# A change to a kernel

A Trainium2 kernel in raw Bass. Each change is traced through the code before it is run; then its result is given, and at the end why.

## The inputs

From the reference program:

~~~python
kernel_name = 'mk_gnn_resnorm_d4_gnn_r32_ef7bf1'
~~~

The reference program's inputs, by name, type and shape:

~~~text
x: float32 [3125, 64]
src: int32 [103125]
dst: int32 [103125]
edge_attr_32: float32 [103125, 32]
edge_type_16: int32 [103125]
edge_weight1: float32 [103125, 1]
L1_gnn_q1_w: float32 [64, 64]
L1_gnn_q1_b: float32 [64]
L1_gnn_k1_w: float32 [64, 64]
L1_gnn_k1_b: float32 [64]
L1_gnn_v1_w: float32 [64, 64]
L1_gnn_v1_b: float32 [64]
L1_gnn_e1_w: float32 [32, 64]
L1_gnn_s1_w: float32 [64, 64]
L1_gnn_s1_b: float32 [64]
L1_gnn_q2_w: float32 [64, 64]
L1_gnn_q2_b: float32 [64]
L1_gnn_k2_w: float32 [64, 64]
L1_gnn_k2_b: float32 [64]
L1_gnn_v2_w: float32 [64, 64]
L1_gnn_v2_b: float32 [64]
L1_gnn_e2_w: float32 [32, 64]
L1_gnn_s2_w: float32 [64, 64]
L1_gnn_s2_b: float32 [64]
L1_gnn_skip_w: float32 [128, 64]
L1_gnn_skip_b: float32 [64]
L2_gnn_weight: float32 [16, 64, 64]
L3_gnn_W1: float32 [3, 128, 64]
L3_gnn_b1: float32 [3, 64]
L3_gnn_W2: float32 [3, 64, 64]
L3_gnn_b2: float32 [3, 64]
~~~

## The kernel

This version passes the check below. Parts that the changes do not touch are left out, as marked.

~~~python
from contextlib import ExitStack
import numpy as np
import concourse.bass as bass
from concourse import mybir
N, D, E, DE, R = 3125, 64, 103125, 32, 16
P = 128
TC = 4
EC = TC * P
C = -(-E // EC)
C += C % 2
CH = C // 2
T = C * TC
# ... lines 13 to 17 left out
TB = -(-T // P)
UA = 2 * 4
GC = UA // 2
GT = GC * TC
# ... lines 22 to 27 stand in the diff
GROUPS = [(b, min(GB, NB - b)) for b in range(0, NB, GB)]
G = len(GROUPS)
KA = D + DE + 1
U = 4
V = 2
BIG = 1e38
EPS = 1e-5
def gnn_kernel(nc, src, typ, wgt, dst_row, dst_prev, dst_tile, first, edge_t, x, W, out):
    f32, i32, bf16, f8 = mybir.dt.float32, mybir.dt.int32, mybir.dt.bfloat16, mybir.dt.float8e4
    u8 = mybir.dt.uint8
    ALU, ACT, AX = mybir.AluOpType, mybir.ActivationFunctionType, mybir.AxisListType
    SUM, ATT, REL, MAX = "sum", "att", "rel", "max"
    ROUNDS = [SUM, ATT, ATT, REL, MAX, MAX, MAX]
    NR = len(ROUNDS)
    def dram(name, shape, dt):
        return nc.dram_tensor(name, shape, dt).ap()
    srcs = [dram(f"src_table{r}", (NP * R if k == REL else NP, D), f32) for r, k in enumerate(ROUNDS)]
    width = [{ATT: KA, MAX: D}.get(k, 0) for k in ROUNDS]
    dsts = [dram(f"dst_table{r}", (NT, 3 * w), bf16) if w else None for r, w in enumerate(width)]
    onehots = dram("onehots", (C, P, EC), u8)
# ... lines 48 to 53 stand in the diff
        def sb(name, shape, dt=f32):
            return ctx.enter_context(nc.sbuf_tensor(name, shape, dt))
        def sem(name):
            return ctx.enter_context(nc.semaphore(name))
        ps = ctx.enter_context(nc.psum_tensor("ps", [P, 8, EC], f32))
# ... lines 59 to 80 left out
        src_i = sb("src_i", [P, T], i32)
# ... lines 82 to 115 left out
        idx = sb("idx", [P, U, 2 * TC], i32)
# ... lines 117 to 120 left out
        xe_a = edges_a[:, 0:UA * TC * KA].rearrange("p (u f) -> p u f", u=UA)
        idx_a = idx[:, :, :].rearrange("p u (h t) -> p (u h) t", h=2)
        sel = sb("sel", [P, U, 3 * EC], f8)
        win_sb = sb("win_sb", [P, U * 2 * TC * 3 * D // 2])
        win = win_sb[:, :].bitcast(bf16).rearrange("p (u f) -> p u f", u=U)
# ... lines 126 to 131 stand in the diff
        pen = sb("pen", [P, V, EC])
# ... lines 133 to 139 stand in the diff
        pens_sb = sb("pens_sb", [GT, NS, PF])
        tile_max = sb("tile_max", [GT, P])
# ... lines 142 to 148 stand in the diff
        run_in = sb("run_in", [1, GT])
# ... lines 150 to 162 stand in the diff
        chain_ps = ps[:, 4, :]
        score_t, first_ps, last_ps = chain_ps[0:GT, 0:P], chain_ps[0:1, P:P + GT], chain_ps[0:1, P + GT:P + 2 * GT]
        run_t = chain_ps[0:GT, P + 2 * GT:P + 2 * GT + 1]
        kept_ps = ps[0:KA, 5, 0:GT]
        weight_ps = ps[:, 5, GT:2 * GT]
# ... lines 168 to 174 left out
        zeros_stored = sem("zeros_stored")
        first_loaded = sem("first_loaded")
# ... lines 177 to 182 stand in the diff
        ids_turned = sem("ids_turned")
        ones_set = sem("ones_set")
# ... lines 185 to 231 left out
        kept = {}
        def shared(name, per_round):
            s_, before = kept.get(name) or (sem(name), 0)
            kept[name] = (s_, before + per_round)
            return Signal(s_, before)
        class Round:
            def __init__(self, r, kind):
# ... lines 239 to 245 stand in the diff
                self.hb_ready = shared("hb_ready", C_)
                if kind in (SUM, REL):
                    self.batch_ready = [shared(f"batch_ready_{h}", 16 * (1 + (kind == SUM)) * len(range(h * U, C, 2 * U)))
# ... lines 249 to 254 left out
                if kind == MAX:
                    self.pen_ready = shared("pen_ready", C_)
                    self.relu_ready = shared("relu_ready", C_)
                    self.lifted = shared("lifted", C_)
                if kind == ATT:
                    self.query_ready = shared("query_ready", C)
# ... lines 261 to 267 stand in the diff
                    self.seg_ready = shared("seg_ready", NG)
                    self.ends_turned = shared("ends_turned", NG)
                    self.run_carried = shared("run_carried", (NG - 1) // NS)
# ... lines 271 to 274 left out
                    self.kept_out = shared("kept_out", NG)
                    self.ref_ready = shared("ref_ready", NG)
# ... lines 277 to 287 stand in the diff
                    each = 2 if kind == MAX else 1
                    self.rows_ready = [shared(f"rows_ready_{s_}", 64 * each * len(range(s_, C_, U))) for s_ in range(U)]
                if kind == MAX:
# ... lines 291 to 297 stand in the diff
        rounds = [Round(r, k) for r, k in enumerate(ROUNDS)]
        def wait(eng, *pairs):
            found = []
            for s, value in pairs:
                if isinstance(value, int) and value <= 0:
                    continue
                if isinstance(s, Signal):
                    s, value = s.sem, value + s.before
                found.append((s, value if isinstance(value, int) else eng.to_reg(value)))
            if not all(isinstance(value, int) for _, value in found):
                eng.wait_ge(pool_pre, PRE_POOL)
            for s, value in found:
                eng.wait_ge(s, value)
        def sources_stored(q):
            if q.kind == REL:
                return [(q.src_stored[s], 16 * ((NB - s + V - 1) // V)) for s in range(V)]
            return [(q.src_stored[0], 16 * (G if q.r else 1))]
        def tables_stored(q):
            return sources_stored(q) + [(x, 16 * ((G - s + V - 1) // V)) for s, x in enumerate(q.dst_stored)]
        def chunks(eng, C, *stages, ring=U):
            lags = [lag for lag, _ in stages]
            head = max(lags) + ring
            def step(t, s, n):
                for lag, body in stages:
                    if not isinstance(t, int) or 0 <= t - lag < C:
                        body(t - lag, (s - lag) % ring, n + (s - lag) // ring)
            for t in range(head):
                step(t, t % ring, t // ring)
            loops = (C - head) // ring
            with eng.Fori(0, loops) as i:
                for k in range(head, head + ring):
                    step(ring * i + k, k % ring, i + k // ring)
            for t in range(head + loops * ring, C + max(lags)):
                step(t, t % ring, t // ring)
        def batch(c, s):
# ... lines 333 to 335 left out
            return s // U, m, slice(c, c + m) if isinstance(c, int) else bass.ds(c, m)
        def group(c, s, n):
# ... lines 338 to 345 stand in the diff
            return q.dve, PLACE[q.r]["dve"][g, name]
        def act_did(q, g, name):
# ... lines 348 to 352 left out
        def one(c):
            return slice(c, c + 1) if isinstance(c, int) else bass.ds(c, 1)
# ... lines 355 to 721 left out
        def _(sp):
# ... lines 723 to 770 left out
            sp.wait_ge(flags_made, 2)
            tile_flags = flags.rearrange("c (j e) -> (c j) e", e=P)
            sp.dma_start(tile_flags[0:whole * P, :].rearrange("(b p) e -> p b e", p=P),
# ... lines 774 to 779 stand in the diff
            sp.dma_start(pens[0:whole * P, :].rearrange("(b p) f -> p b f", p=P), tile_pens[:, 0:whole, :])\
                .then_inc(pens_stored, 16)
            sp.dma_start(pens[whole * P:T, :], tile_pens[0:T - whole * P, whole, :]).then_inc(pens_stored, 16)
            for q in rounds:
                r, k = q.r, q.kind
                kw = KA if k == ATT else D
                table = states[1] if k == ATT else states[0]
                def fetch_batch(c, s, n):
                    if not batch(c, s):
                        return
                    h, m, of = batch(c, s)
# ... lines 791 to 796 left out
                    wait(sp, (q.st_ready, c - U))
# ... lines 798 to 800 left out
                def fetch_edges(c, s, n):
                    wait(sp, (edge_turned, c - U + 1))
                    sp.dma_start(edge_in[:, s % U, :], edge_t[:, cols(c, EC)]).then_inc(edge_loaded[s % U], 16)
                def store_edges(c, s, n):
                    wait(sp, (edge_copied, c + 1))
                    sp.dma_start(edge_rows[cols(c, EC), :].rearrange("(j p) f -> p j f", p=P),
                                 edge_out[:, s % U, :].rearrange("p (j f) -> p j f", f=DE)).then_inc(edge_stored[s % U], 16)
                def fetch_near(c, s, n):
# ... lines 809 to 838 stand in the diff
                                 onehots.rearrange("(h c) p e -> c p h e", h=2)[one(c)]
                                 .rearrange("a p h e -> (a p) h e")).then_inc(q.in_ready[s].sem, 16)
                    for h in range(2):
                        sp.dma_start(sel[h * D:h * D + D, s, 2 * EC:].bitcast(u8),
                                     flags[one(c + h * CH)].to_broadcast([D, EC])).then_inc(q.in_ready[s].sem, 16)
                    fetch_windows(sp, q, c, s, 0)
                def store_onehots(c, s, n):
                    if not batch(c, s):
                        return
                    h, m, of = batch(c, s)
# ... lines 849 to 853 left out
                else:
                    if r == 1:
                        for h in range(2):
# ... lines 857 to 862 stand in the diff
                if k == SUM:
                    chunks(sp, q.steps, (0, fetch_batch), (0, fetch_edges), (3, store_edges), (U + 2, store_onehots),
                           ring=2 * U)
# ... lines 866 to 874 left out
        def _(pool):
# ... lines 876 to 899 left out
            for q in rounds:
                def gather(c, s, n):
                    wait(pool, *sources_stored(q), (q.idx_ready, c + 1), (q.turned, c - U + 1))
                    for j in range(q.per_step * TC):
                        pool.indirect_dma_start(rows[:, s, j * D:(j + 1) * D], None, srcs[q.r],
# ... lines 905 to 911 stand in the diff
                            .then_inc(q.rows_ready[s].sem, 16)
                if q.kind == ATT:
# ... lines 914 to 916 left out
                kw = KA if q.kind == ATT else D
                each, most, least = 16 * q.per_step, -(-q.steps // U), q.steps // U
                pool.wait_ge(ends_made, ENDS_MADE)
                for g, (b0, nb) in enumerate(GROUPS):
                    if g < G - 1 and q.r > 1:
# ... lines 922 to 930 stand in the diff
                            .then_inc(agg_ready[g], 16)
        @block.scalar
        def _(act):
            act.wait_ge(pool_pre, PRE_POOL)
            for l in range(2):
                act.wait_ge(pe_pre, 2 * l + 2)
                nc.scalar.activation(wqT[l][:, :], bank(0, l)[0:D, 0:D + 1], ACT.Copy).then_inc(act_pre, 1)
                nc.scalar.activation(wkebT[l][:, :], bank(0, l)[0:D, P:P + KA], ACT.Copy).then_inc(act_pre, 1)
            act.wait_ge(pe_pre, 6)
            for l in range(2):
                nc.scalar.activation(wquery[l][:, :], bank(1, l)[0:D + 1, 0:KA], ACT.Copy).then_inc(act_pre, 1)
            act.wait_ge(dve_pre, PRE_DEG)
            nc.scalar.activation(deg[:, :], deg[:, :], ACT.Sqrt).then_inc(act_pre, 1)
            for q in rounds:
                k = q.kind
                kw = KA if k == ATT else D
                def indices(c, s, n):
# ... lines 948 to 950 left out
                    wait(act, (q.rows_ready[s], 64 * q.per_step * n))
                    src_idx = rel_i if k == REL else src_i
                    if k == MAX:
                        nc.scalar.activation(idx[:, s, :].rearrange("p (j h) -> p h j", h=2),
                                             src_i[:, :].rearrange("p (h t) -> p h t", h=2)[:, :, cols(c, TC)],
                                             ACT.Copy).then_inc(q.idx_ready.sem, 1)
                        return
                    nc.scalar.activation(idx[:, s, 0:TC], src_idx[:, cols(c, TC)], ACT.Copy).then_inc(q.idx_ready.sem, 1)
                def penalty(c, s, n):
                    wait(act, (q.in_ready[s], 16 * (2 * TC + 3) * (n + 1)), (q.st_ready, c - V + 1))
                    nc.scalar.activation(pen[:, s % V, :], sel[:, s, 2 * EC:], ACT.Copy, scale=BIG, bias=-BIG)\
# ... lines 962 to 982 stand in the diff
                def kept(c, s, n):
                    if not group(c, s, n):
                        return
                    g, gs_, m = group(c, s, n)
# ... lines 987 to 994 stand in the diff
                    g, gs_, m = group(c, s, n)
# ... lines 996 to 1019 stand in the diff
                                         bias=b1[:, q.r - 4:q.r - 3]).then_inc(q.relu_ready.sem, 1)
# ... lines 1021 to 1026 stand in the diff
                                 hb[:, v, 0:TC * kw].rearrange("p (j f) -> p j f", f=kw))\
                        .then_inc(q.st_stored[v].sem, 16)
                def fetch_second(c, s, n):
                    wait(act, (q.turned, c - U + 1))
                    fetch_windows(act, q, c, s, 1)
                def store_pair(c, s, n):
                    wait(act, (q.hb_ready, c + 1))
                    of = hb[:, s, :].rearrange("p (j h f) -> p j h f", h=2, f=D)
                    for h in range(2):
# ... lines 1036 to 1042 stand in the diff
                        for h in range(2):
                            act.wait_ge(sel_stored[h], 16 * len(range(h * U, C, 2 * U)))
# ... lines 1045 to 1053 left out
        def _(pe):
# ... lines 1055 to 1073 left out
            for q in rounds:
# ... lines 1075 to 1082 left out
                def turn(c, s, n):
                    made = [(q.weighted, c + 1)] if k == REL else []
                    wait(pe, (q.rows_ready[s], 64 * (n + 1)), *made, (q.st_ready, c - V + 1))
                    for j in range(TC):
                        last = nc.tensor.matmul(bank(TURNED, s)[0:D, j * P:(j + 1) * P], rows[:, s, j * D:(j + 1) * D],
                                                ident[:, :], is_transpose=True, start=True, stop=True)
                    last.then_inc(q.turned.sem, 1)
                def turn_pair(c, s, n):
                    wait(pe, (q.rows_ready[s], 128 * (n + 1)), (q.in_ready[s], 16 * (2 * TC + 3) * (n + 1)),
                         (q.relu_ready, c - V + 1))
                    for j in range(TC):
# ... lines 1094 to 1096 left out
                        for h in range(2):
                            for i in range(3):
                                last = nc.tensor.matmul(bank(TURNED, s)[h * D:h * D + D, at_j],
                                                        win_pair(s, j, h)[:, i * D:(i + 1) * D],
                                                        sel[:, s, h * EC + j * P:h * EC + (j + 1) * P],
                                                        start=False, stop=i == 2)
# ... lines 1103 to 1112 stand in the diff
                    if not group(c, s, n):
                        return
                    g, gs_, m = group(c, s, n)
                    wait(pe, (q.scored, c + 1), (q.diff_ready, g))
                    nc.tensor.matmul(score_t[0:m, :], score[:, gs_, 0:m], ident[:, :], is_transpose=True,
                                     start=True, stop=True).then_inc(q.score_turned.sem, 1)
                def turn_ends(c, s, n):
                    if not group(c, s, n):
                        return
                    g, gs_, m = group(c, s, n)
                    wait(pe, (q.seg_ready, g + 1), (q.run_ready, 4 * g))
                    for o, e in ((first_ps, 0), (last_ps, P - 1)):
                        last = nc.tensor.matmul(o[:, 0:m], seg_max[0:m, e:e + 1], ident[0:m, 0:m],
                                                is_transpose=True, start=True, stop=True)
                    last.then_inc(q.ends_turned.sem, 1)
                def turn_run(c, s, n):
                    if not group(c, s, n):
                        return
                    g, gs_, m = group(c, s, n)
                    wait(pe, (q.run_ready, 4 * g + 3), (q.ref_ready, g))
                    nc.tensor.matmul(run_t[0:m, :], run_in[:, 0:m], ident[0:1, 0:1], is_transpose=True,
                                     start=True, stop=True).then_inc(q.run_turned.sem, 1)
                def spread_kept(c, s, n):
# ... lines 1136 to 1142 stand in the diff
                    if not group(c, s, n):
                        return
                    g, gs_, m = group(c, s, n)
                    wait(pe, (q.weight_ready, g + 1), (q.kept_out, g + 1))
                    nc.tensor.matmul(weight_ps[:, 0:m], weight_t[0:m, :], ident[0:m, 0:m],
                                     is_transpose=True, start=True, stop=True).then_inc(q.weight_turned.sem, 1)
                def turn_weighted(c, s, n):
                    wait(pe, (q.weighted, c + 1), (q.st_ready, c - V + 1))
                    for j in range(TC):
                        last = nc.tensor.matmul(bank(QUERY, s)[0:KA, j * P:(j + 1) * P],
                                                weighted[:, s % V, j * KA:(j + 1) * KA], ident[:, :],
                                                is_transpose=True, start=True, stop=True)
                    last.then_inc(q.turned.sem, 1)
                def lift(c, s, n):
                    wait(pe, (q.relu_ready, c + 1), (q.st_ready, c - V + 1))
                    nc.tensor.matmul(bank(QUERY, s), w2[:, q.r - 4, :], xe[:, s, :],
                                     start=True, stop=True).then_inc(q.lifted.sem, 1)
                def back(c, s, n):
                    wait(pe, (q.st_ready, c + 1), (q.hb_ready, c - V + 1))
                    w = P if k == MAX else kw
                    for j in range(TC):
                        last = nc.tensor.matmul(bank(BACK, s)[:, j * w:(j + 1) * w],
                                                st[0:w, s % V, j * P:(j + 1) * P], ident[0:w, 0:w],
# ... lines 1166 to 1173 stand in the diff
                    chunks(pe, q.steps, *[(0, turn_edges)] * (k == SUM), (0, turn), (1, back))
                if k == MAX:
# ... lines 1176 to 1180 left out
        def _(dve):
# ... lines 1182 to 1268 left out
            nc.vector.tensor_copy(tile_last[0:T - whole * P, whole:whole + 1].unsqueeze(2),
                                  tile_dst[0:T - whole * P, whole:whole + 1, P - 1:P]).then_inc(rows_set, 1)
# ... lines 1271 to 1277 left out
                                        ALU.is_equal).then_inc(pens_made, 1)
            dve.wait_ge(pens_made, 6)
# ... lines 1280 to 1285 stand in the diff
            dve.wait_ge(rows_set, 3)
            nc.vector.tensor_tensor(row_pen[:, 1, 1:T], first_f[0:1, 1:T], last_row[:, 0:T - 1], ALU.is_equal)\
# ... lines 1288 to 1290 left out
            nc.vector.tensor_tensor(row_pen[:, 0, :], row_pen[:, 0, :], row_pen[:, 1, :], ALU.mult).then_inc(rows_set, 1)
            dve.wait_ge(rows_set, 6)
            nc.vector.tensor_scalar(row_pen[:, :, :], row_pen[:, :, :], BIG, -BIG, ALU.mult, ALU.add).then_inc(rows_set, 1)
            for q in rounds:
                k = q.kind
                kw = KA if k == ATT else D
                def scan(c, s, d0, d1, op0, op1):
                    wait(dve, (q.back, c - V + 1), (q.st_ready, c))
                    first_one = isinstance(c, int) and c == 0
                    w = P if k == MAX else kw
                    init = (0.0 if op1 == ALU.add else -BIG) if first_one else st[0:w, (s - 1) % V, EC - 1:EC]
                    nc.vector.tensor_tensor_scan(st[0:w, s % V, :], d0, d1, init, op0, op1).then_inc(q.st_ready.sem, 1)
# ... lines 1303 to 1310 left out
                def step_plain(c, s, n):
                    if k == SUM:
                        make_onehots(c, s, n)
                    if k == REL:
                        wait(dve, (q.rows_ready[s % U], 64 * (2 * n + s // U + 1)))
                        weighted = rows[:, s % U, 0:TC * D].rearrange("p (j f) -> p j f", f=D)
                        nc.vector.tensor_tensor(weighted, weighted,
                                                wgt_sb[:, cols(c, TC)].unsqueeze(2).to_broadcast([P, TC, D]),
                                                ALU.mult).then_inc(q.weighted.sem, 1)
                        wait(dve, (q.batch_ready[s // U], 16 * (n + 1)))
                    if k == MAX:
                        wait(dve, (q.lifted, c + 1), (q.pen_ready, c + 1))
                        scan(c, s, pen[:, s % V, :], bank(QUERY, s), ALU.add, ALU.max)
                    else:
# ... lines 1325 to 1332 stand in the diff
                    o = (s % GC) * TC
                    nc.vector.reduce_sum(score[:, s // GC, o:o + TC], prod[:, :].rearrange("p (j f) -> p j f", f=KA),
                                         axis=AX.X).then_inc(q.scored.sem, 1)
                def segments(c, s, n):
                    if not group(c, s, n):
                        return
                    g, gs_, m = group(c, s, n)
                    wait(dve, (q.score_turned, g + 1), (q.pens_ready[gs_], 16 * (n + 1)), (q.seg_ready, g))
                    nc.vector.tensor_tensor_scan(tile_max[0:m, :], pens_sb[0:m, gs_, P:2 * P], score_t[0:m, :], -BIG,
                                                 ALU.add, ALU.max).then_inc(q.scanned.sem, 1)
# ... lines 1343 to 1345 left out
                def running(c, s, n):
# ... lines 1347 to 1367 left out
                def differences(c, s, n):
                    if not group(c, s, n):
                        return
                    g, gs_, m = group(c, s, n)
                    wait(dve, (q.run_turned, g + 1), (q.diff_ready, g))
                    nc.vector.scalar_tensor_tensor(ref[0:m, :], pens_sb[0:m, gs_, 0:P], run_t[0:m, :], seg_max[0:m, :],
                                                   ALU.add, ALU.max).then_inc(q.ref_ready.sem, 1)
                    wait(dve, (q.ref_ready, g + 1), (q.weight_turned, g))
# ... lines 1376 to 1383 stand in the diff
                    nc.vector.memset(run[:, 0:1], -BIG).then_inc(ones_set, 1)
# ... lines 1385 to 1391 stand in the diff
                    wait(dve, (q.st_ready, q.steps))
                    nc.vector.tensor_copy(ended[:, :], st[0:D, (q.steps - 1) % V, EC - 1:EC].to_broadcast([D, P]))\
# ... lines 1394 to 1436 left out
~~~

## The check

Each version is built for the chip and then run in the instruction-level simulator with its race detector on. The run must end, and the outputs must be finite and agree with the reference within bounds. A version can fail by a data race, a semaphore race, a deadlock, NaN or inf, wrong values, a read of memory that it has not written, or a refusal by the build. The simulator fills memory that was never written with NaN and refuses most reads of bytes that still belong to an earlier tile. The race detector takes semaphore waits and drains, with what follows from them, as order. Queue order serves between TensorE's matmuls and transposes, except in the row-tile case below; on another engine it does not order a compute instruction's write after an earlier compute instruction's read, whatever the distance. It also counts as data races, when nothing orders them, two engines on one PSUM bank and 32-partition quadrant, reads included; two matmuls from different row tiles of one tiling mode into one bank and quadrant; and two Pool instructions in which different Q7 cores both read or both write the same 16 partitions, the cores being counted from each operand's start partition. A wait on an engine's compute instruction covers its earlier compute instructions. Most reads of SBUF or PSUM bytes last written under another tensor's name are refused, padding included.

## Change 1, to the kernel above

~~~diff
--- before.py
+++ after.py
@@ -22,6 +22,7 @@
 NG = -(-C // GC)
 NS = 2
 LW = GC + 1
+LATE_GROUP = (-C) % GC
 B = 4
 PF = 2 * P + 1
 GB = 4
@@ -48,6 +49,7 @@
     pens = dram("pens", (T, PF), f32)
     edge_rows = dram("edge_rows", (EP, DE), f32)
     flags = dram("flags", (C, EC), u8)
+    carries = dram("carries", (C, EC), f32)
     states = [dram("states_sum", (EP, D), f32), dram("states_att", (EP, KA), f32)]
     ctx = ExitStack()
     with ctx:
@@ -126,6 +128,8 @@
         edge_in = win_sb[0:DE, 0:U * EC].rearrange("p (u e) -> p u e", u=U)
         edge_out = win_sb[:, U * EC:U * EC + U * TC * DE].rearrange("p (u e) -> p u e", u=U)
         dst_b = sb("dst_b", [P, 2 * U, EC], i32)
+        decay = dst_b[0:KA, :, :].bitcast(f32).rearrange("p (g u) e -> p g u e", g=NS)
+        sel_a = sel[:, :, :].rearrange("p u e -> p (u e)")[:, 0:UA * EC].rearrange("p (u e) -> p u e", u=UA)
         tile_same = sb("tile_same", [P, TB, P], f8)
         near = edges_a[0:D, U * EC:U * EC + U * EC // 2].bitcast(f8)\
             .rearrange("p (u e) -> p u e", u=2 * U)
@@ -133,7 +137,6 @@
         tile_dst = pen[:, :, :].rearrange("p v e -> p (v e)")[:, 0:TB * P].bitcast(i32).rearrange("p (b e) -> p b e", b=TB)
         tile_prev = split3[:, :, :].rearrange("p v f -> p (v f)")[:, 0:2 * TB * P].bitcast(i32)\
             .rearrange("p (b e) -> p b e", b=TB)
-        decay = sb("decay", [KA, V, EC])
         prod = sb("prod", [P, TC * KA])
         weighted = sb("weighted", [P, V, TC * KA])
         score = sb("score", [P, NS, GT])
@@ -142,7 +145,6 @@
         seg_max = sb("seg_max", [GT, P])
         ref = sb("ref", [GT, P])
         weight_t = sb("weight_t", [GT, P])
-        weight = sb("weight", [P, NS, GT])
         row_pen = sb("row_pen", [1, 2, T])
         row_pens = sb("row_pens", [1, NS, 2, GT])
         run = sb("run", [1, 1 + NS * GT])
@@ -150,13 +152,14 @@
         run_ref = sb("run_ref", [1, GT])
         run_diff = sb("run_diff", [1, GT])
         kept_row = sb("kept_row", [1, GT])
-        kept_part = sb("kept_part", [KA, NS, GT])
         ones_row = sb("ones_row", [1, P])
         tile_last = sb("tile_last", [P, TB])
         last_row = sb("last_row", [1, T])
         tile_pens = rel_rows[:, :, :].rearrange("p v f -> p (v f)")[:, 0:TB * PF].rearrange("p (b f) -> p b f", b=TB)
         st = sb("st", [P, V, EC])
         hb = sb("hb", [P, U, EC])
+        hb_a = hb[:, :, :].rearrange("p u e -> p (u e)")[:, 0:U * TC * KA].rearrange("p (u f) -> p u f", u=U)
+        tile_carry = hb[:, 2:4, :].rearrange("p u e -> p (u e)")[:, 0:TB * P].rearrange("p (b e) -> p b e", b=TB)
         def bank(n, s):
             return ps[:, V * n + s % V, :]
         TURNED, QUERY, SCORE, BACK = range(4)
@@ -177,6 +180,8 @@
         tiles_loaded = sem("tiles_loaded")
         flags_made = sem("flags_made")
         flags_stored = sem("flags_stored")
+        carries_made = sem("carries_made")
+        carries_stored = sem("carries_stored")
         pens_made = sem("pens_made")
         pens_stored = sem("pens_stored")
         rows_set = sem("rows_set")
@@ -239,7 +244,7 @@
                 self.r, self.kind = r, kind
                 self.steps = CH if kind == MAX else C
                 C_ = self.steps
-                self.idx_ready = shared("idx_ready", C_)
+                self.idx_ready = shared("idx_ready", NG if kind == ATT else C_)
                 self.turned = shared("turned", C_)
                 self.st_ready = shared("st_ready", C_)
                 self.back = shared("back", C_)
@@ -261,7 +266,6 @@
                     self.prod_ready = shared("prod_ready", C)
                     self.scored = shared("scored", C)
                     self.weighted = shared("weighted_rows", C)
-                    self.decay_ready = shared("decay_ready", 2 * C)
                     self.row_pens_ready = shared("row_pens_ready", NG)
                     self.score_turned = shared("score_turned", NG)
                     self.scanned = shared("scanned", NG)
@@ -277,11 +281,11 @@
                     self.diff_ready = shared("diff_ready", NG)
                     self.weight_ready = shared("weight_ready", NG)
                     self.weight_turned = shared("weight_turned", NG)
-                    self.weight_out = shared("weight_out", NG)
                 if kind == ATT:
                     self.rows_ready = [shared(f"rows_ready_a{s_}", 16 * TC * len(range(s_, C, UA))) for s_ in range(UA)]
-                    self.edge_ready = [shared(f"edge_ready_a{s_}", 16 * len(range(s_, C, UA))) for s_ in range(UA)]
-                    self.in_ready = [shared(f"in_ready_a{s_}", 16 * (TC + 1) * len(range(s_, C, U))) for s_ in range(U)]
+                    self.edge_ready = [shared(f"edge_ready_a{s_}", 16 * len(range(2 * s_, C, UA))) for s_ in range(UA // 2)]
+                    self.in_ready = [shared(f"in_ready_a{s_}", 16 * TC * len(range(s_, C, U))) for s_ in range(U)]
+                    self.sel_ready = [shared(f"sel_ready_a{s_}", 16 * len(range(s_, NG, NS))) for s_ in range(NS)]
                     self.pens_ready = [shared(f"pens_ready_{s_}", 16 * len(range(s_, NG, NS))) for s_ in range(NS)]
                     self.near_ready = [shared(f"near_ready_{s_}", 16 * len(range(s_, NG, NS))) for s_ in range(NS)]
                 else:
@@ -291,7 +295,8 @@
                     self.in_ready = [shared(f"in_ready_{s_}", 16 * (2 * TC + 3) * len(range(s_, C_, U))) for s_ in range(U)]
                 uses = [(C_ - s_ + U - 1) // U for s_ in range(U)]
                 self.per_step = 2 if kind == MAX else 1
-                self.st_stored = [shared(f"st_stored_{s_}", 16 * self.per_step * uses[s_]) for s_ in range(U)]
+                self.pairs = range(1, U, 2) if kind == ATT else range(U)
+                self.st_stored = {s_: shared(f"st_stored_{s_}", 16 * self.per_step * uses[s_]) for s_ in self.pairs}
                 self.src_stored = [sem(f"src_stored_{r}_{s_}") for s_ in range(V if kind == REL else 1)]
                 self.dst_stored = [sem(f"dst_stored_{r}_{s_}") for s_ in range(V if width[r] else 0)]
                 self.dve, self.act, self.pe = (shared(f"node_{e}", len(PLACE[r][e])) for e in ("dve", "act", "pe"))
@@ -338,8 +343,8 @@
             if s % GC != GC - 1 and not (isinstance(c, int) and c == C - 1):
                 return None
             return n * NS + s // GC, s // GC, (s % GC + 1) * TC
-        def near_att(v, h):
-            return sel[0:KA, v, (1 + h) * EC:(2 + h) * EC]
+        def of_chunks(c, m, k=1):
+            return slice(c * k, (c + m) * k) if isinstance(c, int) else bass.ds(c * k, m * k)
         def cols(c, k=1):
             return slice(c * k, c * k + k) if isinstance(c, int) else bass.ds(c * k, k)
         def dve_did(q, g, name):
@@ -774,6 +779,11 @@
                          tile_same[:, 0:whole, :].bitcast(u8)).then_inc(flags_stored, 16)
             sp.dma_start(tile_flags[whole * P:T, :], tile_same[0:T - whole * P, whole, :].bitcast(u8))\
                 .then_inc(flags_stored, 16)
+            sp.wait_ge(carries_made, 2)
+            tile_rows = carries.rearrange("c (j e) -> (c j) e", e=P)
+            sp.dma_start(tile_rows[0:whole * P, :].rearrange("(b p) e -> p b e", p=P), tile_carry[:, 0:whole, :])\
+                .then_inc(carries_stored, 16)
+            sp.dma_start(tile_rows[whole * P:T, :], tile_carry[0:T - whole * P, whole, :]).then_inc(carries_stored, 16)
             sp.wait_ge(dve_pre, PRE_SCALED)
             sp.dma_start(srcs[0].rearrange("(b p) f -> p b f", p=P), zn[:, :, :]).then_inc(rounds[0].src_stored[0], 16)
             sp.wait_ge(pens_made, 8)
@@ -809,30 +819,30 @@
                     if s % GC:
                         return
                     gs_, m = s // GC, min(GC, C - c) if isinstance(c, int) else GC
-                    of = slice(c, c + m) if isinstance(c, int) else bass.ds(c, m)
-                    wait(sp, (q.decay_ready, 2 * (c - GC)))
-                    sp.dma_start(sel[:, 0:m, (1 + gs_) * EC:(2 + gs_) * EC].bitcast(u8),
-                                 flags[of, :].rearrange("(o u) e -> o u e", o=1).to_broadcast([P, m, EC]))\
+                    wait(sp, (q.st_ready, c - GC))
+                    sp.dma_start(decay[:, gs_, 0:m, :].rearrange("p u e -> p (u e)"),
+                                 carries[of_chunks(c, m), :].rearrange("(o u) e -> o (u e)", o=1).to_broadcast([KA, m * EC]))\
                         .then_inc(q.near_ready[gs_].sem, 16)
                 def fetch_att(c, s, n):
                     v = s % U
                     if s % GC == 0:
                         gs_, m = s // GC, min(GC, C - c) if isinstance(c, int) else GC
-                        tiles_of = slice(c * TC, (c + m) * TC) if isinstance(c, int) else bass.ds(c * TC, m * TC)
                         wait(sp, (q.ref_ready, n * NS + gs_ - NS + 1))
-                        sp.dma_start(pens_sb[0:m * TC, gs_, :], pens[tiles_of, :]).then_inc(q.pens_ready[gs_].sem, 16)
+                        sp.dma_start(pens_sb[0:m * TC, gs_, :], pens[of_chunks(c, m, TC), :]).then_inc(q.pens_ready[gs_].sem, 16)
                     wait(sp, (q.query_ready, c - U + 1))
-                    sp.dma_start(sel[:, v, 0:EC].bitcast(u8), onehots[one(c)].rearrange("a p e -> (a p) e"))\
-                        .then_inc(q.in_ready[v].sem, 16)
+                    if s % GC == 0:
+                        sp.dma_start(sel_a[:, s:s + m, :].bitcast(u8), onehots[of_chunks(c, m)].rearrange("u p e -> p u e"))\
+                            .then_inc(q.sel_ready[gs_].sem, 16)
                     _, begins = nc.values_load_multi_w_load_instructions(
                         first_i[0:1, cols(c, TC)], engines=[mybir.EngineType.SP],
                         skip_runtime_bounds_check_because="setup puts every edge's node in [0, N] and pads with N")
                     for j in range(TC):
                         sp.dma_start(win_att(v, j), dsts[r][bass.ds(begins[j], P), :]).then_inc(q.in_ready[v].sem, 16)
-                    wait(sp, (q.weighted, c - UA + 1))
-                    sp.dma_start(xe_a[:, s, :].rearrange("p (j f) -> p j f", f=KA)[:, :, D:D + DE],
-                                 edge_rows[cols(c, EC), :].rearrange("(j p) f -> p j f", p=P))\
-                        .then_inc(q.edge_ready[s].sem, 16)
+                    if s % 2 == 0:
+                        wait(sp, (q.weighted, c - UA + 2))
+                        sp.dma_start(xe_a[:, s:s + 2, :].rearrange("p u (j f) -> p (u j) f", f=KA)[:, :, D:D + DE],
+                                     edge_rows[of_chunks(c, 2, EC), :].rearrange("(k p) f -> p k f", p=P))\
+                            .then_inc(q.edge_ready[s // 2].sem, 16)
                 def fetch_pair(c, s, n):
                     wait(sp, (q.pen_ready, c - U + 1), (q.turned, c - U + 1))
                     sp.dma_start(sel[:, s, 0:2 * EC].bitcast(u8).rearrange("p (h e) -> p h e", h=2),
@@ -857,6 +867,7 @@
                             sp.wait_ge(sel_stored[h], 16 * len(range(h * U, C, 2 * U)))
                         sp.wait_ge(zeros_stored, 16 * sum(w > 0 for w in width))
                         sp.wait_ge(pens_stored, 32)
+                        sp.wait_ge(carries_stored, 32)
                         for s in range(U):
                             sp.wait_ge(edge_stored[s], 16 * len(range(s, C, U)))
                     wait(sp, *tables_stored(q))
@@ -905,7 +916,7 @@
                                                 bass.IndirectOffsetOnAxis(ap=idx[:, s, j:j + 1], axis=0))\
                             .then_inc(q.rows_ready[s].sem, 16)
                 def gather_att(c, s, n):
-                    wait(pool, *sources_stored(q), (q.idx_ready, c + 1), (q.weighted, c - UA + 1))
+                    wait(pool, *sources_stored(q), (q.idx_ready, n * NS + s // GC + 1), (q.weighted, c - UA + 1))
                     for j in range(TC):
                         pool.indirect_dma_start(xe_a[:, s, j * KA:j * KA + D], None, srcs[q.r],
                                                 bass.IndirectOffsetOnAxis(ap=idx_a[:, s, j:j + 1], axis=0))\
@@ -922,9 +933,9 @@
                         ends = [nc.values_load(group_ends[P - 1:P, int(q.kind == MAX), e:e + 1],
                                                engines=[mybir.EngineType.Pool], min_val=each, max_val=each * m)
                                 for e, m in ((g, most), (G - 1 + g, least))]
-                        wait(pool, *[(q.st_stored[s], ends[0] if s < q.steps % U else ends[1]) for s in range(U)])
+                        wait(pool, *[(q.st_stored[s], ends[0] if s < q.steps % U else ends[1]) for s in q.pairs])
                     elif g == G - 1 or not g:
-                        wait(pool, *[(q.st_stored[s], each * ((q.steps - s + U - 1) // U)) for s in range(U)])
+                        wait(pool, *[(q.st_stored[s], each * ((q.steps - s + U - 1) // U)) for s in q.pairs])
                     for b in range(b0, b0 + nb):
                         pool.indirect_dma_start(agg[:, b, 0:kw], None, states[1] if q.kind == ATT else states[0],
                                                 bass.IndirectOffsetOnAxis(ap=last_i[:, b:b + 1], axis=0))\
@@ -962,21 +973,22 @@
                         .then_inc(q.pen_ready.sem, 1)
                 def states_out(c, s, n):
                     v, m = s % U, (n * (UA // U) + s // U if k == ATT else n)
-                    wait(act, (q.back, c + 1), (q.st_stored[v], 16 * q.per_step * m))
+                    wait(act, (q.back, c + 1), (q.st_stored[v | 1 if k == ATT else v], 16 * q.per_step * m))
                     if k == MAX:
                         nc.scalar.activation(hb[:, s, :], bank(BACK, s), ACT.Copy).then_inc(q.hb_ready.sem, 1)
                         return
-                    nc.scalar.activation(hb[:, v, 0:TC * kw], bank(BACK, s)[:, 0:TC * kw], ACT.Copy)\
-                        .then_inc(q.hb_ready.sem, 1)
+                    nc.scalar.activation(hb_a[:, v, :] if k == ATT else hb[:, v, 0:TC * kw], bank(BACK, s)[:, 0:TC * kw],
+                                         ACT.Copy).then_inc(q.hb_ready.sem, 1)
                 def edges_back(c, s, n):
                     wait(act, (edge_turned, c + 1), (edge_stored[s], 16 * n))
                     nc.scalar.activation(edge_out[:, s, :], bank(QUERY, s)[:, 0:TC * DE], ACT.Copy).then_inc(edge_copied, 1)
                 def indices_att(c, s, n):
-                    wait(act, (q.rows_ready[s], 16 * TC * n))
-                    nc.scalar.activation(idx_a[:, s, :], src_i[:, cols(c, TC)], ACT.Copy).then_inc(q.idx_ready.sem, 1)
                     if s % GC == 0:
                         gs_, tiles_n = s // GC, min(GT, T - c * TC) if isinstance(c, int) else GT
                         tiles_of = slice(c * TC, c * TC + tiles_n) if isinstance(c, int) else bass.ds(c * TC, GT)
+                        wait(act, (q.scored, c - GC))
+                        nc.scalar.activation(idx[:, :, :].rearrange("p u k -> p (u k)")[:, s * TC:s * TC + tiles_n],
+                                             src_i[:, tiles_of], ACT.Copy).then_inc(q.idx_ready.sem, 1)
                         wait(act, (q.run_ready, 4 * (n * NS + gs_ - NS + 1)))
                         nc.scalar.activation(row_pens[:, gs_, :, 0:tiles_n], row_pen[:, :, tiles_of], ACT.Copy)\
                             .then_inc(q.row_pens_ready.sem, 1)
@@ -987,8 +999,9 @@
                     wait(act, (q.run_ready, 4 * (g + 1)), (q.kept_spread, g))
                     nc.scalar.activation(kept_row[:, 0:m], run_diff[:, 0:m], ACT.Exp, scale=float(D) ** -0.5)\
                         .then_inc(q.kept_ready.sem, 1)
-                    wait(act, (q.kept_spread, g + 1))
-                    nc.scalar.activation(kept_part[:, gs_, 0:m], kept_ps[:, 0:m], ACT.Copy).then_inc(q.kept_out.sem, 1)
+                    wait(act, (q.kept_spread, g + 1), (q.near_ready[gs_], 16 * (n + 1)))
+                    starts = decay[:, gs_, :, :].rearrange("p u (j e) -> p (u j) e", e=P)[:, 0:m, 0:1]
+                    nc.scalar.activation(starts, kept_ps[:, 0:m].unsqueeze(2), ACT.Copy).then_inc(q.kept_out.sem, 1)
                 def weights(c, s, n):
                     if not group(c, s, n):
                         return
@@ -996,24 +1009,6 @@
                     wait(act, (q.diff_ready, g + 1))
                     nc.scalar.activation(weight_t[0:m, :], weight_t[0:m, :], ACT.Exp, scale=float(D) ** -0.5)\
                         .then_inc(q.weight_ready.sem, 1)
-                    wait(act, (q.weight_turned, g + 1), (q.weighted, GC * (g - NS + 1)))
-                    nc.scalar.activation(weight[:, gs_, 0:m], weight_ps[:, 0:m], ACT.Copy).then_inc(q.weight_out.sem, 1)
-                def weigh(c, s, n):
-                    gs_, o = s // GC, (s % GC) * TC
-                    wait(act, (q.weight_out, n * NS + gs_ + 1), (q.turned, c - V + 1))
-                    for j in range(TC):
-                        last = nc.scalar.activation(weighted[:, s % V, j * KA:(j + 1) * KA],
-                                                    xe_a[:, s, j * KA:(j + 1) * KA], ACT.Copy,
-                                                    scale=weight[:, gs_, o + j:o + j + 1])
-                    last.then_inc(q.weighted.sem, 1)
-                def decays(c, s, n):
-                    gs_, o = s // GC, (s % GC) * TC
-                    to = decay[:, s % V, :].rearrange("p (j e) -> p j e", e=P)
-                    wait(act, (q.near_ready[gs_], 16 * (n + 1)), (q.kept_out, n * NS + gs_ + 1), (q.st_ready, c - V + 1))
-                    nc.scalar.activation(to[:, :, 1:P], near_att(s % U, gs_).rearrange("p (j e) -> p j e", e=P)[:, :, 1:P],
-                                         ACT.Copy).then_inc(q.decay_ready.sem, 1)
-                    nc.scalar.activation(to[:, :, 0:1], kept_part[:, gs_, o:o + TC].unsqueeze(2), ACT.Copy)\
-                        .then_inc(q.decay_ready.sem, 1)
                 def features(c, s, n):
                     wait(act, (q.turned, c + 1), (q.lifted, c - U + 1))
                     nc.scalar.activation(xe[:, s, :], bank(TURNED, s), ACT.Relu,
@@ -1021,6 +1016,13 @@
                 table = states[1] if k == ATT else states[0]
                 def store_states(c, s, n):
                     v = s % U
+                    if k == ATT:
+                        if s % 2:
+                            wait(act, (q.hb_ready, c + 1))
+                            act.dma_start(table[of_chunks(c - 1, 2, EC), :].rearrange("(k p) f -> p k f", p=P),
+                                          hb_a[:, v - 1:v + 1, :].rearrange("p u (j f) -> p (u j) f", f=KA))\
+                                .then_inc(q.st_stored[v].sem, 16)
+                        return
                     wait(act, (q.hb_ready, c + 1))
                     e = slice(c * EC, (c + 1) * EC) if isinstance(c, int) else bass.ds(c * EC, EC)
                     act.dma_start(table[e, :].rearrange("(j p) f -> p j f", p=P),
@@ -1036,7 +1038,15 @@
                         act.dma_start(states[0][edges(c, h), :].rearrange("(j p) f -> p j f", p=P), of[:, :, h, :])\
                             .then_inc(q.st_stored[s].sem, 16)
                 if k == ATT:
-                    chunks(act, q.steps, (B + 2, kept), (B + 2, weights), (B + LW, weigh), (B + LW, decays), (0, indices_att),
+                    def group_weights(c, s, n):
+                        if not (isinstance(c, int) and c == C - 1):
+                            kept(c, s, n)
+                            weights(c, s, n)
+                    def last_weights(c, s, n):
+                        if isinstance(c, int) and c == C - 1:
+                            kept(c, s, n)
+                            weights(c, s, n)
+                    chunks(act, q.steps, (B + 2, group_weights), (B + 2 + LATE_GROUP, last_weights), (0, indices_att),
                            (B + LW + 3, states_out), (B + LW + 4, store_states), ring=UA)
                 elif k == MAX:
                     if q.r == 4:
@@ -1103,10 +1113,11 @@
                     last.then_inc(q.turned.sem, 1)
                 def query(c, s, n):
                     v = s % U
-                    wait(pe, (q.in_ready[v], 16 * (TC + 1) * (n * (UA // U) + s // U + 1)), (q.prod_ready, c - V + 1))
+                    wait(pe, (q.in_ready[v], 16 * TC * (n * (UA // U) + s // U + 1)), (q.sel_ready[s // GC], 16 * (n + 1)),
+                         (q.prod_ready, c - V + 1))
                     for j in range(TC):
                         for i in range(3):
-                            last = nc.tensor.matmul(bank(TURNED, s)[:, j * KA:(j + 1) * KA], sel[:, v, j * P:(j + 1) * P],
+                            last = nc.tensor.matmul(bank(TURNED, s)[:, j * KA:(j + 1) * KA], sel_a[:, s, j * P:(j + 1) * P],
                                                     win_att(v, j)[:, i * KA:(i + 1) * KA], start=i == 0, stop=i == 2)
                     last.then_inc(q.query_ready.sem, 1)
                 def turn_scores(c, s, n):
@@ -1136,7 +1147,7 @@
                     if not group(c, s, n):
                         return
                     g, gs_, m = group(c, s, n)
-                    wait(pe, (q.kept_ready, g + 1), (q.weight_out, g))
+                    wait(pe, (q.kept_ready, g + 1), (q.kept_out, g), (q.weighted, GC * g))
                     nc.tensor.matmul(kept_ps[:, 0:m], ones_row[:, 0:KA], kept_row[:, 0:m],
                                      start=True, stop=True).then_inc(q.kept_spread.sem, 1)
                 def turn_weights(c, s, n):
@@ -1166,8 +1177,16 @@
                                                 is_transpose=True, start=True, stop=True)
                     last.then_inc(q.back.sem, 1)
                 if k == ATT:
-                    chunks(pe, q.steps, (0, query), (2, turn_run), (1, turn_scores), (2, spread_kept), (2, turn_weights),
-                           (LW, turn_weighted), (LW + 2, back), (1, turn_ends), ring=UA)
+                    def group_weights(c, s, n):
+                        if not (isinstance(c, int) and c == C - 1):
+                            spread_kept(c, s, n)
+                            turn_weights(c, s, n)
+                    def last_weights(c, s, n):
+                        if isinstance(c, int) and c == C - 1:
+                            spread_kept(c, s, n)
+                            turn_weights(c, s, n)
+                    chunks(pe, q.steps, (0, query), (2, turn_run), (1, turn_scores), (2, group_weights),
+                           (2 + LATE_GROUP, last_weights), (LW, turn_weighted), (LW + 2, back), (1, turn_ends), ring=UA)
                 elif k == MAX:
                     chunks(pe, q.steps, (0, turn_pair), (1, lift), (2, back))
                 else:
@@ -1280,6 +1299,9 @@
             for m, b in ((P, slice(0, whole)), (T - whole * P, slice(whole, whole + 1))):
                 nc.vector.tensor_scalar(tile_pens[0:m, b, :], tile_pens[0:m, b, :], BIG, -BIG, ALU.mult, ALU.add)\
                     .then_inc(pens_made, 1)
+            dve.wait_ge(flags_made, 2)
+            for m, b in ((P, slice(0, whole)), (T - whole * P, slice(whole, whole + 1))):
+                nc.vector.tensor_copy(tile_carry[0:m, b, :], tile_same[0:m, b, :]).then_inc(carries_made, 1)
             dve.wait_ge(ids_turned, 1)
             nc.vector.tensor_copy(last_row[:, :], last_ids[:, 0:T]).then_inc(rows_set, 1)
             nc.vector.memset(row_pen[:, 1, 0:1], 0.0).then_inc(rows_set, 1)
@@ -1325,8 +1347,8 @@
                         wait(dve, (q.turned, c + 1))
                         scan(c, s, near[:, s, :], bank(TURNED, s)[0:D, :], ALU.mult, ALU.add)
                 def product(c, s, n):
-                    wait(dve, (q.query_ready, c + 1), (q.rows_ready[s], 16 * TC * (n + 1)), (q.edge_ready[s], 16 * (n + 1)),
-                         (q.scored, c))
+                    wait(dve, (q.query_ready, c + 1), (q.rows_ready[s], 16 * TC * (n + 1)),
+                         (q.edge_ready[s // 2], 16 * (n + 1)), (q.scored, c))
                     nc.vector.tensor_tensor(prod[:, :], bank(TURNED, s)[:, 0:TC * KA], xe_a[:, s, :], ALU.mult)\
                         .then_inc(q.prod_ready.sem, 1)
                     wait(dve, (q.prod_ready, c + 1))
@@ -1376,8 +1398,15 @@
                     nc.vector.tensor_tensor(weight_t[0:m, :], score_t[0:m, :], ref[0:m, :], ALU.subtract)\
                         .then_inc(q.diff_ready.sem, 1)
                 def accumulate(c, s, n):
-                    wait(dve, (q.turned, c + 1), (q.decay_ready, 2 * (c + 1)))
-                    scan(c, s, decay[:, s % V, :], bank(QUERY, s)[0:KA, :], ALU.mult, ALU.add)
+                    wait(dve, (q.turned, c + 1), (q.kept_out, n * NS + s // GC + 1))
+                    scan(c, s, decay[:, s // GC, s % GC, :], bank(QUERY, s)[0:KA, :], ALU.mult, ALU.add)
+                def weigh(c, s, n):
+                    o = (s % GC) * TC
+                    wait(dve, (q.weight_turned, n * NS + s // GC + 1), (q.turned, c - V + 1))
+                    nc.vector.tensor_tensor(weighted[:, s % V, :].rearrange("p (j f) -> p j f", f=KA),
+                                            xe_a[:, s, :].rearrange("p (j f) -> p j f", f=KA),
+                                            weight_ps[:, o:o + TC].unsqueeze(2).to_broadcast([P, TC, KA]), ALU.mult)\
+                        .then_inc(q.weighted.sem, 1)
                 if q.r == 1:
                     nc.vector.memset(xe_a.rearrange("p u (j f) -> p (u j) f", f=KA)[:, :, KA - 1:KA], 1.0)\
                         .then_inc(ones_set, 1)
@@ -1385,7 +1414,7 @@
                     dve.wait_ge(ones_set, 2)
                 if k == ATT:
                     chunks(dve, q.steps, (2, differences), (0, product), (1, segments), (LW + 1, accumulate),
-                           (1, running), ring=UA)
+                           (LW, weigh), (1, running), ring=UA)
                 else:
                     chunks(dve, q.steps, (0, step_plain), ring=U if k == MAX else 2 * U)
                 if k == MAX:
~~~

### Trace

1. Hunks in order.
- Constants: `LATE_GROUP`, which is 2 for C=202.
- DRAM: `carries` (C, EC) f32.
- Views: `decay` becomes a view of `dst_b`, `sel_a` is eight 512-byte slots of `sel`. The old `decay`, `weight` and `kept_part` go.
- `hb_a` (four slots of 388) and `tile_carry` (`hb[:, 2:4, :]`) are new views of `hb`.
- Semaphores: `carries_made` and `carries_stored` are added. `idx_ready` counts NG in ATT. `decay_ready` and `weight_out` go. `edge_ready` is per pair, `in_ready` is 16*TC, `sel_ready` is new, `st_stored` exists for odd slots only in ATT.
- SP: stores `carries`; `fetch_near` broadcasts them into `decay`; one-hots load by group and edge rows by pair; r==1 waits for `carries_stored`.
- Pool: group index wait and `q.pairs`.
- ACT: `states_out` uses `hb_a`; indices by group; `kept` writes the tile starts into `decay`; `weigh` and `decays` are removed; pair stores; late last group.
- PE: `query` reads `sel_a`; `spread_kept` has new waits; late last group.
- DVE: makes `tile_carry`; `product` uses the pair semaphore; `accumulate` reads `decay`; `weigh` moves here.

2. Sizes. EC=512, C=202, T=808, TB=7, NG=51, KA=97, TC*KA=388. The last group holds chunks 200 and 201, so m=8 tiles. `sel_a` takes 4096 of 6144 bytes. `hb_a` takes 1552 of 2048 elements. `tile_carry` takes 896 of 1024. `decay` is [97, 2, 4, 512]. All fit, and SBUF use falls.

3. One-hot slots. `fetch_att` at c=8 writes slots 0..3 after `query_ready` reaches 5, so chunks 0..4 are read; the slots held 0..3. At c=200, m=2 and slots 0 and 1 are written. `query` waits `(q.sel_ready[s // GC], 16 * (n + 1))`, one DMA per eight chunks per half. That closes it.

4. Edge pairs. The load for c and c+1 overwrites c-8 and c-7. `(q.weighted, c - UA + 2)` means chunks up to c-7 are weighed, and `weigh` is the last reader. `product` waits for `edge_ready[s // 2]` at 16(n+1). C is even, so no pair hangs over the end.

5. Indices. `idx_a` slot s is flat column 4s, which matches `s * TC`. The rewrite waits for `(q.scored, c - GC)`: chunks up to c-5 have consumed their gathered rows, and the slots held c-8..c-5. Pool waits for n*2+s//4+1, the group number plus one. Sound.

6. Is DVE `weigh` legal and ordered? It has one PSUM input, `weight_ps`, and one SBUF input, `xe_a`, with an SBUF f32 output. The Trainium skill's PSUM page allows one PSUM tensor input. `weighted` slot reuse is covered by `turned` at c-1. Bank 5: `spread_kept` waits for `weighted` GC*g before PE touches it, `turn_weights` waits for `kept_out`, and DVE waits for `weight_turned`. PE, ACT and DVE therefore never meet there.

7. Does the last group deadlock? For g=50, PE needs `weighted` 200, which is `weigh(199)` at DVE step 204. Ahead of it, `accumulate(198)` needs `turned` 199, issued at PE step 203. `last_weights` sits at step 201+4=205, later than that. A middle group, g=10, spreads at PE step 45 and needs DVE step 44, which needs `turn_weighted(38)` at PE step 43. ACT for g=50 is at step 209, and `states_out(196)` before it needs only PE step 203. No cycle there.

8. `fetch_near` at c waits for `st_ready` c-4, the scan of c-5 at DVE step c+1, which follows `product(c+1)`. SP must have issued `fetch_att(c+1)` first. The SP `chunks` call for ATT is left out, so the lag cannot be read and nothing is concluded. A lag of 3 to 6 works.

9. `decay` reuse. Group g overwrites g-2, chunks c-8..c-5, and `st_ready` c-4 covers those scans. ACT writes the starts only after `near_ready`, and DVE waits for `kept_out`. The round-0 readers of `dst_b` are one-hot makers, closed for SP by `sel_stored` before round 1.

10. Pair stores. `states_out` for c waits for `st_stored[v|1]` at 16*(c//4), the count of earlier uses of that pair. Pool's pairs 1 and 3 total 51 and 50, which agrees with `ends[0]` and `ends[1]` for 202%4=2.

11. Who writes `hb` after `tile_carry`? DVE fills it and raises `carries_made` to 2. SP then issues two DMAs that read `hb[:, 2:4]`, flat elements 1024..1919, each with `.then_inc(carries_stored, 16)`. SP goes on without waiting. The only wait shown is `sp.wait_ge(carries_stored, 32)` under `if r == 1`. The semaphore is new, so no unchanged hidden line can name it.

12. Is `hb` free until round 1? Round 0 is SUM, and its `states_out` writes `hb[:, v, 0:TC * kw]` with `v = s % U`. Chunk 2 writes flat 1024..1279 and chunk 3 writes 1536..1791, both inside `tile_carry`. The waits are `(q.back, c + 1)` and `(q.st_stored[v], 16 * q.per_step * m)` with m=0, and the latter vanishes for value 0. `back` leads to `st_ready`, `turned`, `rows_ready` and `src_stored`, none of which is `carries_stored`.

13. Does the later `srcs[0]` store on SP's queue order it? Its `src_stored` increment gates the gathers, but the Trainium skill's DMA page says that completion is not FIFO per issuing engine and that a dependent access must wait for the first DMA's own semaphore. Issue order on SP therefore does not finish the carries DMA's read of `hb`. The pens store reads `rel_rows` and gives no help. The ACT write against the DMA read of `hb` stays unordered.

14. Weighing. The ring and group arithmetic closes, and the unseen `fetch_near` lag is a lesser doubt. The `hb` overlap arises in round 0, before any ATT step. The forecast is a data race between the `carries` store reading `tile_carry` and ACT's round-0 write of `hb` slots 2 and 3.

Verdict before the run: it fails with a data race (chance of passing: 22 in 100).

### Result

The version passed the check. It also gave the right result on a Trainium2 chip.

## Why change 1 passed

A near version deadlocked:

~~~text
DeadlockException: Deadlock detected!
simulate(): machine quiescent with 7 timeline(s) still parked — deadlock:
  Core 0: DVE waits for PE, PE waits for DVE.
  The program has branches, so an instruction said to be still to come may never run.
  Core 0: DVE is stuck at I-17313 (EventSemaphore, just before kernel.py:1362): ends_turned (Sem176) is 1 and must be >= 2. PE I-12304 (Matmult, kernel.py:1127) would add 1, but comes 11 instructions after I-12291, where PE is stuck; 12 more instructions would add to it.
[cut]
~~~

From that version to this one:

~~~diff
--- before.py
+++ after.py
@@ -23,4 +23,5 @@
 NS = 2
 LW = GC + 1
+LATE_GROUP = (-C) % GC
 B = 4
 PF = 2 * P + 1
@@ -1038,5 +1039,13 @@
                             .then_inc(q.st_stored[s].sem, 16)
                 if k == ATT:
-                    chunks(act, q.steps, (B + 2, kept), (B + 2, weights), (0, indices_att),
+                    def group_weights(c, s, n):
+                        if not (isinstance(c, int) and c == C - 1):
+                            kept(c, s, n)
+                            weights(c, s, n)
+                    def last_weights(c, s, n):
+                        if isinstance(c, int) and c == C - 1:
+                            kept(c, s, n)
+                            weights(c, s, n)
+                    chunks(act, q.steps, (B + 2, group_weights), (B + 2 + LATE_GROUP, last_weights), (0, indices_att),
                            (B + LW + 3, states_out), (B + LW + 4, store_states), ring=UA)
                 elif k == MAX:
@@ -1139,5 +1148,5 @@
                         return
                     g, gs_, m = group(c, s, n)
-                    wait(pe, (q.kept_ready, g + 1), (q.kept_out, g))
+                    wait(pe, (q.kept_ready, g + 1), (q.kept_out, g), (q.weighted, GC * g))
                     nc.tensor.matmul(kept_ps[:, 0:m], ones_row[:, 0:KA], kept_row[:, 0:m],
                                      start=True, stop=True).then_inc(q.kept_spread.sem, 1)
@@ -1146,5 +1155,5 @@
                         return
                     g, gs_, m = group(c, s, n)
-                    wait(pe, (q.weight_ready, g + 1), (q.kept_out, g + 1), (q.weighted, GC * g))
+                    wait(pe, (q.weight_ready, g + 1), (q.kept_out, g + 1))
                     nc.tensor.matmul(weight_ps[:, 0:m], weight_t[0:m, :], ident[0:m, 0:m],
                                      is_transpose=True, start=True, stop=True).then_inc(q.weight_turned.sem, 1)
@@ -1169,6 +1178,14 @@
                     last.then_inc(q.back.sem, 1)
                 if k == ATT:
-                    chunks(pe, q.steps, (0, query), (2, turn_run), (1, turn_scores), (2, spread_kept), (2, turn_weights),
-                           (LW, turn_weighted), (LW + 2, back), (1, turn_ends), ring=UA)
+                    def group_weights(c, s, n):
+                        if not (isinstance(c, int) and c == C - 1):
+                            spread_kept(c, s, n)
+                            turn_weights(c, s, n)
+                    def last_weights(c, s, n):
+                        if isinstance(c, int) and c == C - 1:
+                            spread_kept(c, s, n)
+                            turn_weights(c, s, n)
+                    chunks(pe, q.steps, (0, query), (2, turn_run), (1, turn_scores), (2, group_weights),
+                           (2 + LATE_GROUP, last_weights), (LW, turn_weighted), (LW + 2, back), (1, turn_ends), ring=UA)
                 elif k == MAX:
                     chunks(pe, q.steps, (0, turn_pair), (1, lift), (2, back))
@@ -1398,5 +1415,5 @@
                 if k == ATT:
                     chunks(dve, q.steps, (2, differences), (0, product), (1, segments), (LW + 1, accumulate),
-                           (1, running), (LW, weigh), ring=UA)
+                           (LW, weigh), (1, running), ring=UA)
                 else:
                     chunks(dve, q.steps, (0, step_plain), ring=U if k == MAX else 2 * U)
~~~

The tightest place is the order of stages within one step. At PE step 8, `turn_weighted` for chunk 3 comes before `turn_ends` for group 1 and needs `weighted` 4. DVE supplies it in step 8 with `weigh(3)`. This version lists `(LW, weigh), (1, running)`, so that increment precedes `running`'s wait for `ends_turned` 2. The near version listed `running` first. Its message shows the cycle: DVE at `ends_turned` 1 needing 2, and the PE matmul that would add it 11 instructions behind the stuck I-12291. The message does not name PE's wait; it is likely `turn_weighted`'s `(q.weighted, c + 1)`.

The code decides this: each queue's order plus its waits must leave no cycle.

The other lines guard later places (not run without them). `LATE_GROUP` = 2 puts the last PE group at step 205. At 203 it would need `weighted` 200, from DVE step 204, behind `accumulate(198)`, which needs `turned` 199 from later in PE step 203. ACT's last group goes to 209, after `states_out(195)`, which frees PE's `back(197)`. Moving `(q.weighted, GC * g)` to `spread_kept` keeps PE off bank 5 while DVE reads `weight_ps`.

The trace in hindsight. The forecast was wrong. Step 13 was the error. It read completion as unordered and assumed that this left the `carries` DMA's read of `hb` open. The hazard is an earlier read against a later write. The DMA page says that within one queue of one SDMA engine, when a later descriptor completes, an earlier one has finished reading. The `srcs[0]` store follows on SP with 128 partitions on both sides, so k is 16 and all engines are covered. The round-0 gathers wait for its `src_stored` 16, and `turned`, `st_ready` and `back` carry that to ACT. Which edge the detector used is not shown; likely this one. Step 12 had listed `src_stored` in that chain.

Step 7 counted steps well for the last group but never compared `running` with `weigh` inside one step against `turn_weighted` before `turn_ends`, the place where the near version hung. Step 8's "A lag of 3 to 6 works" was asserted without derivation.

To carry over. When a DMA's source buffer is reused, check whether a later DMA on the same queue, spread over every engine the first used, is awaited: that settles the earlier read. When a stage moves to another engine's software pipeline, compare the stage order within one step on both engines.
